# A change to a kernel

A Trainium2 kernel in Tile. Each change is traced through the code before it is run; then its result is given, and at the end why.

## The inputs

From the reference program:

~~~python
kernel_name = 'mk_gps_d1_gnn_r8_d37a01'
~~~

The reference program's inputs, by name, type and shape:

~~~text
x: float32 [6250, 256]
src: int32 [100000]
dst: int32 [100000]
L0_gnn_W_w: float32 [256, 256]
L0_gnn_W_b: float32 [256]
L0_gnn_a_w: float32 [512]
L0_gnn_a_b: float32 [1]
L0_mix_Wq: float32 [256, 256]
L0_mix_Wkv: float32 [512, 256]
L0_mix_Wproj: float32 [256, 256]
L0_mix_bproj: float32 [256]
L0_ffn_router_w: float32 [8, 256]
L0_ffn_w1: float32 [8, 256, 256]
L0_ffn_b1: float32 [8, 256]
L0_ffn_w2: float32 [8, 256, 256]
L0_ffn_b2: float32 [8, 256]
~~~

## The kernel

This version passes the check below. Parts that the changes do not touch are left out, as marked.

~~~python
import struct
from contextlib import ExitStack
import concourse.bass as bass
import concourse.tile as tile
from concourse import mybir
from concourse.masks import make_identity
from concourse._compat import with_exitstack
F32 = mybir.dt.float32
F16 = mybir.dt.float16
BF16 = mybir.dt.bfloat16
I32 = mybir.dt.int32
I16 = mybir.dt.int16
# ... lines 13 to 15 left out
AX = mybir.AxisListType
PSUM = bass.MemoryType.PSUM
DRAM = bass.MemoryType.DRAM
P = 128
N = 6250
D = 256
E = 100000
H = 8
NX = 8
NT = (N + P - 1) // P
NP = NT * P
CH = 17
CAP = CH * P
SLOTS = P * 1024
KB = 0x3C000000
PADSRC = 7000
RW = 516
RF = RW // 2
GR = 4
TILE_GROUPS = [list(range(g, min(g + GR, NT))) for g in range(0, NT, GR)]
def bits_to_float(b):
    return struct.unpack("<f", struct.pack("<I", b))[0]
def rows_of(t):
    return min(P, N - t * P)
@with_exitstack
def gps_kernel(ctx: ExitStack, tc: tile.TileContext, x, src, dst, W_w, W_b, a_w, a_b,
               Wq, Wkv, Wproj, bproj, router_w, w1, b1, w2, b2, out):
    nc = tc.nc
    V, S, G, T, SP = nc.vector, nc.scalar, nc.gpsimd, nc.tensor, nc.sync
    cpool = ctx.enter_context(tc.tile_pool(name="const", bufs=1))
    dpool = ctx.enter_context(tc.tile_pool(name="dram", bufs=1, space=DRAM))
    def const(shape, dt, name):
        return cpool.tile(shape, dt, name=name, tag=name)
    table = dpool.tile([NP, RF], F32, name="table")
    keys_d = dpool.tile([SLOTS], I32, name="keys_d")
    srcs_d = dpool.tile([SLOTS], I16, name="srcs_d")
    x2p_d = [dpool.tile([len(g) * P, D], F32, name=f"x2p_d{i}") for i, g in enumerate(TILE_GROUPS)]
    ident = const([P, P], F32, "ident")
    make_identity(nc, ident)
    ident16 = const([P, P], F16, "ident16")
    V.tensor_copy(ident16, ident)
    ones = const([P, P], F32, "ones")
    V.memset(ones, 1.0)
    ones16 = const([P, P], F16, "ones16")
    V.memset(ones16, 1.0)
    mhalf = const([P, GR], F32, "mhalf")
    V.memset(mhalf, -0.5)
    iota_sc = const([P, P, CH], F16, "iota_sc")
    G.iota(iota_sc, pattern=[[1, P], [0, CH]], base=0, channel_multiplier=0,
           allow_small_or_imprecise_dtypes=True)
    nid = const([P, NT], F32, "nid")
    G.iota(nid, pattern=[[P, NT]], base=0, channel_multiplier=1,
           allow_small_or_imprecise_dtypes=True)
    frd = const([P, NT, 2], F32, "frd")
    frm = const([P, NT, 4], BF16, "frm")
    st_i = const([1, NT + 1], I32, "st_i")
    shift = const([P, 1], F32, "shift")
    w1h = const([P, 2, NX, D], F16, "w1h")
    w1l = const([P, 2, NX, D], F16, "w1l")
    w2h = const([P, 2, NX, D], F16, "w2h")
    w2l = const([P, 2, NX, D], F16, "w2l")
    rwh = const([P, 2, NX], F16, "rwh")
    rwl = const([P, 2, NX], F16, "rwl")
    b1t = const([P, 2, NX], F32, "b1t")
    b2s = const([3 * NX, D], F16, "b2s")
    def split(hi, lo, v):
        S.copy(hi, v)
        V.tensor_tensor(lo, v, hi, op=ALU.subtract)
    with ExitStack() as pro:
        wp = pro.enter_context(tc.tile_pool(name="pro", bufs=1))
        rp = pro.enter_context(tc.tile_pool(name="prot", bufs=2))
        srt_ps = pro.enter_context(tc.tile_pool(name="srtp", bufs=1, space=PSUM))
        pps = pro.enter_context(tc.tile_pool(name="pps", bufs=1, space=PSUM))
        sI = wp.tile([125, 800], I32, name="sI")
        SP.dma_start(out=sI, in_=src.rearrange("(p c) -> p c", p=125))
        dI = wp.tile([125, 800], I32, name="dI")
        S.dma_start(out=dI, in_=dst.rearrange("(p c) -> p c", p=125))
        K0 = wp.tile([P, 1024], F32, name="K0")
        G.memset(K0, bits_to_float(KB | (PADSRC << 13)))
        V.tensor_scalar(sI, sI, 13, KB, op0=ALU.logical_shift_left, op1=ALU.bitwise_or)
        V.tensor_tensor(K0[:125, :800].bitcast(I32), sI, dI, op=ALU.bitwise_or)
        def load_T(dst_h, dst_l, w, rows):
            for r in range(0, rows, P):
                wt = rp.tile([P, D], F32, name="wt", tag="xn")
                SP.dma_start(out=wt, in_=w[r:r + P, :])
                for kc in range(2):
                    p = pps.tile([P, 512], F32, name="p_wt", tag="xt")
                    T.transpose(p[:, :P], wt[:, kc * P:(kc + 1) * P], ident)
                    if dst_l is None:
                        S.copy(dst_h[:, kc, r:r + P], p[:, :P])
                    else:
                        split(dst_h[:, kc, r:r + P], dst_l[:, kc, r:r + P], p[:, :P])
# ... lines 108 to 111 left out
        SP.dma_start(out=we[:, :, :D], in_=W_w.rearrange("(k p) o -> p k o", p=P))
        acol = wp.tile([P, 4], F32, name="acol")
        with nc.allow_non_contiguous_dma(reason="a_w by column"):
            SP.dma_start(out=acol, in_=a_w.rearrange("(j p) -> p j", p=P))
        wwt = wp.tile([P, 2, D], F32, name="wwt")
        load_T_tmp = wwt
        for r in range(2):
            for kc in range(2):
                p = pps.tile([P, 512], F32, name="p_wt", tag="xt")
                T.transpose(p[:, :P], we[:, r, kc * P:(kc + 1) * P], ident)
                S.copy(load_T_tmp[:, kc, r * P:(r + 1) * P], p[:, :P])
        for r in range(2):
            p = pps.tile([P, 512], F32, name="p_wt", tag="xt")
            for kc in range(2):
                T.matmul(p[:, :2], wwt[:, kc, r * P:(r + 1) * P], acol[:, kc::2],
                         start=(kc == 0), stop=(kc == 1))
            S.copy(we[:, r, D:], p[:, :2])
        split(weh, wel, we)
        be = wp.tile([1, NW], F32, name="be")
        SP.dma_start(out=be[:, :D], in_=W_b[None, :])
        bcol = wp.tile([P, 2], F32, name="bcol")
        ab = wp.tile([1, 1], F32, name="ab")
        with nc.allow_non_contiguous_dma(reason="bias by column"):
            SP.dma_start(out=bcol, in_=W_b.rearrange("(k p) -> p k", p=P))
            SP.dma_start(out=ab, in_=a_b[None, :])
        p = pps.tile([P, 512], F32, name="p_wt", tag="xt")
        for kc in range(2):
            T.matmul(p[0:1, :2], bcol[:, kc:kc + 1], acol[:, kc::2], start=(kc == 0), stop=(kc == 1))
        S.copy(be[:, D:], p[0:1, :2])
        V.tensor_tensor(be[:, D + 1:], be[:, D + 1:], ab, op=ALU.add)
        def bias_rows(b, w, name):
# ... lines 143 to 145 left out
            SP.dma_start(out=two[0:1, :], in_=hl[:, 0, :])
            SP.dma_start(out=two[1:2, :], in_=hl[:, 1, :])
# ... lines 148 to 158 left out
        SP.dma_start(out=bp, in_=bproj[None, :])
        bp2 = bias_rows(bp, D, "bp2")
        xT = wp.tile([P, 4, NP], F16, name="xT")
        def load_x(g):
            xt = rp.tile([P, GR, D], F32, name="xt", tag="big")
            full = [t for t in g if rows_of(t) == P]
            if full:
                n = len(full)
                SP.dma_start(out=xt[:, :n, :],
                             in_=x[full[0] * P:(full[0] + n) * P, :].rearrange("(n p) d -> p n d", p=P))
            for i, t in enumerate(g):
                r = rows_of(t)
                if r < P:
                    G.memset(xt[:, i, :], 0.0)
                    SP.dma_start(out=xt[:r, i, :], in_=x[t * P:t * P + r, :])
            return xt
        def mm3(ps, lh, w_h, w_l, last):
            k = 0
            for kc in range(2):
                for a, b in ((lh[kc], w_h), (lh[2 + kc], w_h), (lh[kc], w_l)):
                    T.matmul(ps, a, b[:, kc, :], start=(k == 0), stop=(k == 5 and last))
                    k += 1
        def elu_exp(ps):
            neg_ = rp.tile([P, D], F32, name="eneg")
            S.activation(neg_, ps, AF.Relu, scale=-1.0)
            e_ = rp.tile([P, D], F32, name="eexp")
            S.activation(e_, neg_, AF.Exp, scale=-1.0)
            return e_
        ctx_ps = pps.tile([P, 512], F32, name="ctx_ps", tag="ctx")
        def project(g):
            xt = load_x(g)
            n = len(g)
            st = rp.tile([P, GR, 6], F32, name="bst")
            mv = rp.tile([P, GR, 2], F32, name="bmv")
            rstd = rp.tile([P, GR], F32, name="rstd")
            nmr = rp.tile([P, GR], F32, name="nmr")
            for i in range(n):
                V.bn_stats(st[:, i, :], xt[:, i, :])
                V.bn_aggr(mv[:, i, :], st[:, i, :])
            G.tensor_scalar(rstd[:, :n], mv[:, :n, 1], 1e-5, None, op0=ALU.add)
            G.tensor_tensor(rstd[:, :n], rstd[:, :n], mhalf[:, :n], op=ALU.pow)
            G.tensor_tensor(nmr[:, :n], mv[:, :n, 0], rstd[:, :n], op=ALU.mult)
            G.tensor_scalar(nmr[:, :n], nmr[:, :n], -1.0, None, op0=ALU.mult)
            rt32 = rp.tile([P, GR, RF], F32, name="rt32")
            rt = rt32.bitcast(F16)
            G.memset(rt[:, :, D:D + 2], 1.0)
            for i, t in enumerate(g):
                c0 = t * P
                r = rows_of(t)
                xn = rp.tile([P, D], F32, name="xn", tag="xn")
                S.activation(xn, xt[:, i, :], AF.Identity, scale=rstd[:, i:i + 1], bias=nmr[:, i:i + 1])
                cat = rp.tile([P, 2, D], F16, name="cat", tag="cat")
                S.activation(cat[:, 0, :], xt[:, i, :], AF.Identity, scale=rstd[:, i:i + 1], bias=nmr[:, i:i + 1])
                G.tensor_tensor(cat[:, 1, :], xn, cat[:, 0, :], op=ALU.subtract)
                SP.dma_start(out=xT[:, :, c0:c0 + P], in_=cat.rearrange("p a d -> p (a d)"), transpose=True)
                lh = [xT[:, j, c0:c0 + P] for j in range(4)]
                pw = pps.tile([P, 512], F32, name="p_wh", tag="wh")
                mm3(pw[:, :NW], lh, weh, wel, False)
                T.matmul(pw[:, :NW], ones16[0:2, :], be2, start=False, stop=True)
                w32 = rp.tile([P, NW], F32, name="w32")
                S.copy(w32, pw[:, :NW])
                S.copy(rt[:, i, :D], pw[:, :D])
                G.tensor_tensor(rt[:, i, D + 4:RW], w32[:, :D], rt[:, i, :D], op=ALU.subtract)
                G.tensor_copy(frd[:, t, :], w32[:, D:])
                G.tensor_copy(rt32[:, i, P + 1:P + 2], w32[:, D:D + 1])
# ... lines 224 to 227 left out
                V.scalar_tensor_tensor(k1, pk[:, :D], 0.0, ek, op0=ALU.max, op1=ALU.add)
                v1 = rp.tile([P, D], F32, name="v1", tag="v1")
                S.copy(v1, pk[:, D:])
                for hh in range(2):
                    cs = slice(hh * P, (hh + 1) * P)
                    T.matmul(ctx_ps[:, cs], v1[:r, cs], k1[:r, cs], start=(t == 0 and hh == 0), stop=False)
                T.matmul(ctx_ps[:, 2 * P:2 * P + D], ones[:r, :], k1[:r, :], start=False, stop=(t == NT - 1))
            SP.dma_start(out=table[g[0] * P:(g[0] + n) * P, :].rearrange("(n p) w -> p n w", p=P),
                         in_=rt32[:, :n, :])
        for g in TILE_GROUPS:
            project(g)
        for dh, dl, w in ((w1h, w1l, w1), (w2h, w2l, w2)):
            for e in range(0, NX, 2):
                ws = rp.tile([P, 2, 2, D], F32, name="ws", tag="big")
                for kc in range(2):
                    SP.dma_start(out=ws[:, kc, :, :], in_=w[e:e + 2, kc * P:(kc + 1) * P, :].rearrange("e p f -> p e f"))
                G.tensor_copy(dh[:, :, e:e + 2, :], ws)
                G.tensor_tensor(dl[:, :, e:e + 2, :], ws, dh[:, :, e:e + 2, :], op=ALU.subtract)
        rws = wp.tile([NX, D], F32, name="rws")
        SP.dma_start(out=rws, in_=router_w)
        for kc in range(2):
            p = pps.tile([P, 512], F32, name="p_wt", tag="xt")
            T.transpose(p[:, :NX], rws[:, kc * P:(kc + 1) * P], ident[:NX, :NX])
            split(rwh[:, kc, :], rwl[:, kc, :], p[:, :NX])
        with nc.allow_non_contiguous_dma(reason="b1 by column"):
            for kc in range(2):
                SP.dma_start(out=b1t[:, kc, :], in_=b1[:, kc * P:(kc + 1) * P].rearrange("e p -> p e"))
        b2f = wp.tile([3 * NX, D], F32, name="b2f")
        for j in range(3):
            SP.dma_start(out=b2f[j * NX:(j + 1) * NX, :], in_=b2)
        b2h = wp.tile([3 * NX, D], F16, name="b2h")
        S.copy(b2h, b2f)
        b2l = wp.tile([3 * NX, D], F16, name="b2l")
        V.tensor_tensor(b2l, b2f, b2h, op=ALU.subtract)
        SP.dma_start(out=b2s[0:2 * NX, :], in_=b2h[0:2 * NX, :])
        SP.dma_start(out=b2s[2 * NX:, :], in_=b2l[2 * NX:, :])
        ksum = wp.tile([P, D], F32, name="ksum")
        S.copy(ksum, ctx_ps[:, 2 * P:])
        rks = wp.tile([P, D], F32, name="rks")
        V.tensor_scalar(rks, ksum, 1e-30, None, op0=ALU.max)
        V.reciprocal(rks, rks)
        ctxT = wp.tile([P, 2, P], F32, name="ctxT")
        G.memset(ctxT, 0.0)
        for hh in range(2):
            for j in range(4):
                b = slice(j * 32, (j + 1) * 32)
                c = slice(hh * P + j * 32, hh * P + (j + 1) * 32)
                V.tensor_tensor(ctxT[b, hh, b], ctx_ps[b, c], rks[b, c], op=ALU.mult)
        mph = wp.tile([P, 2, D], F16, name="mph")
        mpl = wp.tile([P, 2, D], F16, name="mpl")
        for hh in range(2):
            p = pps.tile([P, 512], F32, name="p_wt", tag="xt")
            T.matmul(p[:, :D], ctxT[:, hh, :], wpt[:, hh, :], start=True, stop=True)
            split(mph[:, hh, :], mpl[:, hh, :], p[:, :D])
        def mix(gi, g):
            n = len(g)
            xt = load_x(g)
            x2 = rp.tile([P, GR, D], F32, name="x2s")
            den = rp.tile([P, GR, H], F32, name="den")
            qks = []
            for i, t in enumerate(g):
# ... lines 289 to 293 left out
                V.scalar_tensor_tensor(q1, pq[:, :D], 0.0, eq, op0=ALU.max, op1=ALU.add)
                qk = rp.tile([P, D], F32, name="qk", bufs=GR)
                G.tensor_tensor(qk, q1, ksum, op=ALU.mult)
                V.tensor_reduce(den[:, i, :], qk.rearrange("p (h d) -> p h d", h=H), axis=AX.X, op=ALU.add)
                qks.append(qk)
            V.tensor_scalar(den[:, :n, :], den[:, :n, :], 1e-6, None, op0=ALU.max)
            V.reciprocal(den[:, :n, :], den[:, :n, :])
            for i, t in enumerate(g):
                q2 = rp.tile([P, D], F32, name="q2", tag="k1")
                G.tensor_tensor(q2.rearrange("p (h d) -> p h d", h=H), qks[i].rearrange("p (h d) -> p h d", h=H),
                                den[:, i, :].unsqueeze(2).to_broadcast([P, H, D // H]), op=ALU.mult)
                cat = rp.tile([P, 2, D], F16, name="cat", tag="cat")
                S.copy(cat[:, 0, :], q2)
                G.tensor_tensor(cat[:, 1, :], q2, cat[:, 0, :], op=ALU.subtract)
                qT = rp.tile([P, 4, P], F16, name="qT")
                SP.dma_start(out=qT, in_=cat.rearrange("p a d -> p (a d)"), transpose=True)
                po = pps.tile([P, 512], F32, name="p_o", tag="wh")
                mm3(po[:, :D], [qT[:, j, :] for j in range(4)], mph, mpl, False)
                T.matmul(po[:, :D], ones16[0:2, :], bp2, start=False, stop=True)
                V.tensor_tensor(x2[:, i, :], po[:, :D], xt[:, i, :], op=ALU.add)
            SP.dma_start(out=x2p_d[gi].rearrange("(n p) d -> p n d", p=P), in_=x2[:, :n, :])
        for gi, g in enumerate(TILE_GROUPS):
            mix(gi, g)
        with tc.high_priority():
            sgi = wp.tile([P, 8], I32, name="sgi")
            sg = wp.tile([P, 10], F32, name="sg")
            ip = wp.tile([P, 1], I32, name="ip")
            G.iota(ip, pattern=[[0, 1]], base=0, channel_multiplier=1)
            for c in range(7):
                V.tensor_scalar(sgi[:, c:c + 1], ip, c, 3, op0=ALU.logical_shift_right, op1=ALU.bitwise_and)
            V.tensor_scalar(sgi[:, 7:8], ip, 1, None, op0=ALU.bitwise_and)
            V.tensor_copy(sg[:, 0:8], sgi)
            V.tensor_scalar(sg[:, 0:7], sg[:, 0:7], -1.5, None, op0=ALU.add)
            V.tensor_tensor(sg[:, 0:7], sg[:, 0:7], sg[:, 0:7], op=ALU.mult)
            V.tensor_scalar(sg[:, 0:7], sg[:, 0:7], 1.0, None, op0=ALU.is_gt)
            V.tensor_scalar(sg[:, 0:7], sg[:, 0:7], 2.0, -1.0, op0=ALU.mult, op1=ALU.add)
            V.tensor_scalar(sg[:, 8:9], sg[:, 7:8], -2.0, 1.0, op0=ALU.mult, op1=ALU.add)
            V.tensor_scalar(sg[:, 9:10], sg[:, 7:8], 2.0, -1.0, op0=ALU.mult, op1=ALU.add)
            def neg(v, s=-1.0):
                V.tensor_scalar(v, v, s, None, op0=ALU.mult)
            def stage(d, s_, w, in_psum):
                sv = s_.rearrange("p (g two s) -> p g two s", two=2, s=w)
                dv = d.rearrange("p (g two s) -> p g two s", two=2, s=w)
                hi = sv[:, :, 1, :]
                if in_psum:
                    up = rp.tile([P, 512], F32, name="srtu")
                    uv = up.rearrange("p (g s) -> p g s", s=w)
                    S.copy(uv, hi)
                    hi = uv
                V.tensor_tensor(dv[:, :, 0, :], sv[:, :, 0, :], hi, op=ALU.min)
                V.tensor_tensor(dv[:, :, 1, :], sv[:, :, 0, :], hi, op=ALU.max)
            def swap_layout(s_):
                ps = srt_ps.tile([P, 1024], F32, name="srtp", tag="srtp")
                for j in range(8):
                    T.transpose(ps[:, j * P:(j + 1) * P], s_[:, j * P:(j + 1) * P], ident)
                return ps
            cur = rp.tile([P, 1024], F32, name="srt")
            V.tensor_copy(cur, K0)
            for k in range(1, 18):
                b = 1 << (k - 1)
                ps = False
                if k == 1:
                    neg(cur.rearrange("p (g two s) -> p g two s", two=2, s=2)[:, :, 1, :])
                elif k <= 9:
                    neg(cur.rearrange("p (g s) -> p g s", s=4 * b)[:, :, b:3 * b])
                elif k == 10:
                    neg(cur[:, :512], sg[:, 8:9])
                    neg(cur[:, 512:], sg[:, 9:10])
                else:
                    neg(cur, sg[:, k - 11:k - 10])
                if k >= 11:
                    w = 1 << (k - 11)
                    cur = swap_layout(cur)
                    ps = True
                    while w >= 1:
                        d = rp.tile([P, 1024], F32, name="srt")
                        stage(d, cur, w, ps)
                        cur, ps = d, False
                        w //= 2
                    cur = swap_layout(cur)
                    ps = True
                w = 1 << (min(k, 10) - 1)
                while w >= 1:
                    d = rp.tile([P, 1024], F32, name="srt")
                    stage(d, cur, w, ps)
                    cur, ps = d, False
                    w //= 2
            SP.dma_start(out=keys_d.rearrange("(p c) -> p c", p=P), in_=cur.bitcast(I32))
            s32 = wp.tile([P, 1024], I32, name="s32")
            V.tensor_scalar(s32, cur.bitcast(I32), 13, 0x1FFF, op0=ALU.logical_shift_right, op1=ALU.bitwise_and)
            s16 = wp.tile([P, 1024], I16, name="s16")
            V.tensor_copy(s16, s32)
            SP.dma_start(out=srcs_d.rearrange("(p c) -> p c", p=P), in_=s16)
        cnt = wp.tile([P, NT + 1], F32, name="cnt")
        negb = wp.tile([P, NT + 1], F32, name="negb")
        for t in range(NT + 1):
            G.memset(negb[:, t:t + 1], -bits_to_float(KB | (t * P << 13)) if t == 0 else
                     -bits_to_float((KB | (t * P << 13)) - 1))
        for t in range(1, NT + 1):
            sgn = rp.tile([P, 800], BF16, name="sgn")
            S.activation(sgn[:125], K0[:125, :800], AF.Sign, bias=negb[:125, t:t + 1], scale=1.0,
                         accum_out=cnt[:125, t:t + 1])
        V.memset(cnt[:, 0:1], 800.0)
        cps = pps.tile([P, 512], F32, name="cps", tag="xt")
        T.matmul(cps[0:1, :NT + 1], ones[:125, 0:1], cnt[:125, :], start=True, stop=True)
        V.tensor_scalar(st_i, cps[0:1, :NT + 1], -0.5, 0.5 * E, op0=ALU.mult, op1=ALU.add)
        V.tensor_copy(frm[:, :, 0], frd[:, :, 1])
        fra = wp.tile([P, NT], F32, name="fra")
        V.tensor_tensor(fra, frd[:, :, 1], frm[:, :, 0], op=ALU.subtract)
        V.tensor_copy(frm[:, :, 1], fra)
        V.tensor_tensor(fra, fra, frm[:, :, 1], op=ALU.subtract)
        V.tensor_copy(frm[:, :, 2], fra)
        mn = wp.tile([P, 1], F32, name="mn")
        V.tensor_reduce(mn, frd[:, :, 0], axis=AX.X, op=ALU.min)
        p = pps.tile([P, 512], F32, name="p_wt", tag="xt")
        T.transpose(p[0:1, :P], mn, ident)
        mn1 = wp.tile([1, 1], F32, name="mn1")
        V.tensor_reduce(mn1, p[0:1, :P], axis=AX.X, op=ALU.min)
        V.tensor_scalar(mn1, mn1, -1.0, 1.0, op0=ALU.mult, op1=ALU.add)
        p = pps.tile([P, 512], F32, name="p_wt", tag="xt")
        T.matmul(p[:, 0:1], ones[0:1, :], mn1, start=True, stop=True)
        V.tensor_copy(shift, p[:, 0:1])
# ... lines 416 to 629 stand in the diff
def kernel(**inputs):
    import numpy as _np
    import concourse.bacc as _bacc
    import concourse.tile as _tile
    from concourse import mybir as _mybir
    from concourse.bass_utils import run_bass_kernel_spmd as _run
    nc = _bacc.Bacc("TRN2", target_bir_lowering=False, num_devices=1)
    arrays, args = {}, []
    for name in _INS:
        a = _np.ascontiguousarray(inputs[name])
        arrays[f"in_{name}_dram"] = a
        args.append(nc.dram_tensor(f"in_{name}_dram", a.shape, _mybir.dt.from_np(a.dtype), kind="ExternalInput").ap())
    for i, (shape, dtype) in enumerate(_OUTS):
        dt = _mybir.dt.from_np(_np.dtype(dtype))
        args.append(nc.dram_tensor(f"out_{i}_dram", shape, dt, kind="ExternalOutput").ap())
    with _tile.TileContext(nc) as tc:
        gps_kernel(tc, *args)
    r = _run(nc, [arrays], core_ids=[0])
    got = tuple(r.results[0][f"out_{i}_dram"] for i in range(len(_OUTS)))
    return got[0]
~~~

## The check

Each version is built for the chip and then run in the instruction-level simulator with its race detector on. The run must end, and the outputs must be finite and agree with the reference within bounds. A version can fail by a data race, a semaphore race, a deadlock, NaN or inf, wrong values, a read of memory that it has not written, or a refusal by the build. The simulator fills memory that was never written with NaN and refuses most reads of bytes that still belong to an earlier tile. Tile gives a tile its slot at its first write; tiles of one tag take their slots in the order in which the code first writes them, while other ready work may be reordered; a deadlock over slots is found when the kernel is built.

## Change 1, to the kernel above

~~~diff
--- before.py
+++ after.py
@@ -416,214 +416,409 @@
     gp = ctx.enter_context(tc.tile_pool(name="gp", bufs=3))
     mp = ctx.enter_context(tc.tile_pool(name="mp", bufs=2))
     ps1 = ctx.enter_context(tc.tile_pool(name="ps1", bufs=1, space=PSUM))
+    nid_e = const([P, NX], F32, "nid_e")
+    G.iota(nid_e, pattern=[[1, NX]], base=0, channel_multiplier=0, allow_small_or_imprecise_dtypes=True)
+    def row(v):
+        return v.unsqueeze(1).to_broadcast([P, P, CH])
+    A = {}
+    M = {}
+    def keys(t):
+        a = A[t] = {}
+        reg = SP.value_load(st_i[0:1, t:t + 1], min_val=0, max_val=E)
+        key = mp.tile([P, CH], I32, name="key", bufs=3)
+        SP.dma_start(out=key, in_=keys_d[bass.ds(reg, CAP)].rearrange("(p c) -> p c", p=P))
+        a["srow"] = mp.tile([P, CAP], I16, name="srow", bufs=2)
+        SP.dma_start(out=a["srow"], in_=srcs_d[bass.ds(reg, CAP)].partition_broadcast(P))
+        a["x2"] = mp.tile([P, D], F32, name="x2", bufs=4)
+        SP.dma_start(out=a["x2"], in_=x2p_d[t // GR][(t % GR) * P:(t % GR + 1) * P, :])
+        a["key"] = key
+    def index(t):
+        a = A[t]
+        a["di"] = mp.tile([P, CH], I32, name="di", bufs=3)
+        V.tensor_scalar(a["di"], a["key"], 0x1FFF, None, op0=ALU.bitwise_and)
+        si = mp.tile([P, CH], I32, name="si", bufs=2)
+        V.tensor_scalar(si, a["key"], 13, 0x1FFF, op0=ALU.logical_shift_right, op1=ALU.bitwise_and)
+        a["sl"] = mp.tile([P, CH], F16, name="sl", bufs=4)
+        V.tensor_scalar(a["sl"], si, float(-t * P), None, op0=ALU.add)
     def gather(t):
-        reg = SP.value_load(st_i[0:1, t:t + 1], min_val=0, max_val=E)
-        key = mp.tile([P, CH], I32, name="key", bufs=4)
-        SP.dma_start(out=key, in_=keys_d[bass.ds(reg, CAP)].rearrange("(p c) -> p c", p=P))
-        srow = mp.tile([P, CAP], I16, name="srow", bufs=2)
-        SP.dma_start(out=srow, in_=srcs_d[bass.ds(reg, CAP)].partition_broadcast(P))
-        di = mp.tile([P, CH], I32, name="di", bufs=4)
-        V.tensor_scalar(di, key, 0x1FFF, None, op0=ALU.bitwise_and)
-        si = mp.tile([P, CH], I32, name="si", bufs=4)
-        V.tensor_scalar(si, key, 13, 0x1FFF, op0=ALU.logical_shift_right, op1=ALU.bitwise_and)
-        sl = mp.tile([P, CH], F16, name="sl", bufs=4)
-        V.tensor_scalar(sl, si, float(-t * P), None, op0=ALU.add)
-        gt = gp.tile([P, CH, RF], F32, name="gt")
+        a = A[t]
+        a["g32"] = gp.tile([P, CH, RF], F32, name="gt")
+        a["gt"] = a["g32"].bitcast(F16)
+        a["fd"] = a["g32"][:, :, P + 1]
         for c in range(CH):
-            G.indirect_dma_start(out=gt[:, c, :], out_offset=None, in_=table[:, :],
-                                 in_offset=bass.IndirectOffsetOnAxis(ap=di[:, c:c + 1], axis=0))
-        return dict(srow=srow, sl=sl, gt=gt)
-    def attend(t, g):
-        g32, sl = g["gt"], g["sl"]
-        gt = g32.bitcast(F16)
-        row = lambda v: v.unsqueeze(1).to_broadcast([P, P, CH])
-        fd = g32[:, :, P + 1]
-        oh = mp.tile([P, P, CH], F16, name="oh")
-        V.tensor_tensor(oh, iota_sc, row(sl), op=ALU.is_equal)
-        st = mp.tile([P, CAP], BF16, name="st")
-        V.tensor_scalar(st, g["srow"], nid[:, t:t + 1], None, op0=ALU.is_equal)
+            G.indirect_dma_start(out=a["g32"][:, c, :], out_offset=None, in_=table[:, :],
+                                 in_offset=bass.IndirectOffsetOnAxis(ap=a["di"][:, c:c + 1], axis=0))
+    def one_hot(t):
+        a = A[t]
+        a["oh"] = mp.tile([P, P, CH], F16, name="oh")
+        V.tensor_tensor(a["oh"], iota_sc, row(a["sl"]), op=ALU.is_equal)
+        tick()
+        a["st"] = mp.tile([P, CAP], BF16, name="st")
+        V.tensor_scalar(a["st"], a["srow"], nid[:, t:t + 1], None, op0=ALU.is_equal)
+        tick()
+    def seg_max(t):
+        a = A[t]
         fp = mp.tile([P, CH], F16, name="fp")
-        V.tensor_scalar(fp, fd, shift, None, op0=ALU.add)
+        V.tensor_scalar(fp, a["fd"], shift, None, op0=ALU.add)
+        tick()
         mm = mp.tile([P, P, CH], F16, name="mm", bufs=1)
-        V.tensor_tensor(mm, oh, row(fp), op=ALU.mult)
+        V.tensor_tensor(mm, a["oh"], row(fp), op=ALU.mult)
+        tick()
         t8 = mp.tile([P, P, 8], F16, name="t8", bufs=1)
         V.tensor_tensor(t8, mm[:, :, 0:8], mm[:, :, 8:16], op=ALU.max)
+        tick()
         V.tensor_tensor(t8[:, :, 0:4], t8[:, :, 0:4], t8[:, :, 4:8], op=ALU.max)
+        tick()
         V.tensor_tensor(t8[:, :, 0:2], t8[:, :, 0:2], t8[:, :, 2:4], op=ALU.max)
-        tm = mp.tile([P, P], F16, name="tm")
+        tick()
+        tm = a["tm"] = mp.tile([P, P], F16, name="tm")
         V.tensor_tensor(tm.unsqueeze(2), t8[:, :, 0:1], t8[:, :, 1:2], op=ALU.max)
+        tick()
         V.tensor_tensor(tm.unsqueeze(2), tm.unsqueeze(2), mm[:, :, 16:17], op=ALU.max)
-        pm = ps1.tile([P, P], F16, name="pm", tag="sm")
-        T.transpose(pm, tm, ident16)
-        mx = mp.tile([P, 2], F32, name="mx")
-        V.tensor_reduce(mx[:, 0:1], pm, axis=AX.X, op=ALU.max)
-        V.tensor_scalar(mx[:, 0:1], mx[:, 0:1], shift, frd[:, t, 1:2], op0=ALU.subtract, op1=ALU.add)
-        V.scalar_tensor_tensor(frm[:, t, 3:4], mx[:, 0:1], 0.2, mx[:, 0:1], op0=ALU.mult, op1=ALU.max)
-        pl = ps1.tile([P, CH, 4], F32, name="pl", tag="pl")
+        tick()
+    def seg_max_T(t):
+        a = A[t]
+        a["pm"] = ps1.tile([P, P], F16, name="pm", tag="sm")
+        T.transpose(a["pm"], a["tm"], ident16)
+    def seg_shift(t):
+        a = A[t]
+        mx = mp.tile([P, 1], F32, name="mx")
+        V.tensor_reduce(mx, a["pm"], axis=AX.X, op=ALU.max)
+        V.tensor_scalar(mx, mx, shift, frd[:, t, 1:2], op0=ALU.subtract, op1=ALU.add)
+        V.scalar_tensor_tensor(frm[:, t, 3:4], mx, 0.2, mx, op0=ALU.mult, op1=ALU.max)
+    def lookup(t):
+        a = A[t]
+        a["pl"] = ps1.tile([P, CH, 4], F32, name="pl", tag="pl")
         for c in range(CH):
-            T.matmul(pl[:, c, :], st[:, c:CAP:CH], frm[:, t, :], start=True, stop=True)
+            T.matmul(a["pl"][:, c, :], a["st"][:, c:CAP:CH], frm[:, t, :], start=True, stop=True)
+    def score(t):
+        a = A[t]
         z = mp.tile([P, CH], F32, name="z")
-        z3 = mp.tile([P, CH], F32, name="z3")
-        V.tensor_reduce(z, pl[:, :, 0:3], axis=AX.X, op=ALU.add)
-        V.tensor_tensor(z, z, fd, op=ALU.add)
+        V.tensor_reduce(z, a["pl"][:, :, 0:3], axis=AX.X, op=ALU.add)
+        V.tensor_tensor(z, z, a["fd"], op=ALU.add)
         V.scalar_tensor_tensor(z, z, 0.2, z, op0=ALU.mult, op1=ALU.max)
-        V.tensor_tensor(z, z, pl[:, :, 3], op=ALU.subtract)
-        S.activation(z3, z, AF.Exp)
+        V.tensor_tensor(z, z, a["pl"][:, :, 3], op=ALU.subtract)
+        a["ez"] = mp.tile([P, CH], F32, name="ez")
+        S.activation(a["ez"], z, AF.Exp)
+    def weight(t):
+        a = A[t]
         wh = mp.tile([P, CH], F16, name="wh")
-        V.tensor_copy(wh, z3)
-        wl = mp.tile([P, CH], F16, name="wl")
-        V.tensor_tensor(wl, z3, wh, op=ALU.subtract)
-        ah = mp.tile([P, P, CH], F16, name="ah")
-        V.tensor_tensor(ah, oh, row(wh), op=ALU.mult)
-        al = mp.tile([P, P, CH], F16, name="al")
-        V.tensor_tensor(al, oh, row(wl), op=ALU.mult)
-        pg = ps1.tile([P, 512], F32, name="pg", tag="pg", bufs=1)
+        V.tensor_copy(wh, a["ez"])
+        wl = mp.tile([P, CH], F32, name="wl")
+        V.tensor_tensor(wl, a["ez"], wh, op=ALU.subtract)
+        a["ah"] = mp.tile([P, P, CH], F16, name="ah", bufs=1)
+        V.tensor_tensor(a["ah"], a["oh"], row(wh), op=ALU.mult)
+        a["al"] = mp.tile([P, P, CH], F16, name="al", bufs=1)
         for c in range(CH):
-            T.matmul(pg[:, :D + 1], ah[:, :, c], gt[:, c, :D + 1], start=(c == 0), stop=False)
-            T.matmul(pg[:, :D + 1], al[:, :, c], gt[:, c, :D + 1], start=False, stop=False)
-            T.matmul(pg[:, :D], ah[:, :, c], gt[:, c, D + 4:RW], start=False, stop=(c == CH - 1))
-        rd = mp.tile([P, 1], F32, name="rd")
-        V.tensor_scalar(rd, pg[:, D:D + 1], 1e-30, None, op0=ALU.max)
-        V.reciprocal(rd, rd)
-        hp = mp.tile([P, D], F32, name="hp")
-        S.activation(hp, pg[:, :D], AF.Relu, scale=rd)
-        return hp
+            S.activation(a["al"][:, :, c], a["oh"][:, :, c], AF.Copy, scale=wl[:, c:c + 1])
+    def aggregate(t):
+        a = A[t]
+        gt = a["gt"]
+        pg = a["pg"] = ps1.tile([P, 512], F32, name="pg", tag="pg")
+        for c in range(CH):
+            T.matmul(pg[:, :D + 1], a["ah"][:, :, c], gt[:, c, :D + 1], start=(c == 0), stop=False)
+            T.matmul(pg[:, :D], a["ah"][:, :, c], gt[:, c, D + 4:RW], start=False, stop=False)
+        for c in range(CH):
+            T.matmul(pg[:, :D + 1], a["al"][:, :, c], gt[:, c, :D + 1], start=False, stop=(c == CH - 1))
     def rsqrt(v):
         w = v.shape[-1]
         yi = mp.tile([P, w], I32, name="rq_i")
         V.tensor_scalar(yi, v.bitcast(I32), 1, None, op0=ALU.logical_shift_right)
+        yield
         V.tensor_scalar(yi, yi, -1.0, float(0x5F3759DF), op0=ALU.mult, op1=ALU.add)
+        yield
         y = mp.tile([P, w], F32, name="rq_y")
         q = mp.tile([P, w], F32, name="rq_q")
         cur = yi.bitcast(F32)
         for it in range(3):
             V.tensor_tensor(q, cur, cur, op=ALU.mult)
+            yield
             V.tensor_tensor(q, q, v, op=ALU.mult)
+            yield
             V.tensor_scalar(q, q, -0.5, 1.5, op0=ALU.mult, op1=ALU.add)
+            yield
             V.tensor_tensor(v if it == 2 else y, cur, q, op=ALU.mult)
+            yield
             cur = y
-    def moe_in(gi, g, hps):
-        n = len(g)
-        x2 = mp.tile([P, GR, D], F32, name="x2")
-        SP.dma_start(out=x2[:, :n, :], in_=x2p_d[gi].rearrange("(n p) d -> p n d", p=P))
-        bst = mp.tile([P, GR, 6], F32, name="bst2")
-        mv = mp.tile([P, GR, 2], F32, name="mv2")
-        rs = mp.tile([P, GR], F32, name="rs2")
-        nm = mp.tile([P, GR], F32, name="nm2")
-        r1 = mp.tile([P, GR], F32, name="r12")
-        acc = mp.tile([P, GR, D], F32, name="acc")
-        tT = mp.tile([P, 4, GR * P], F16, name="tT")
-        th, tl = tT[:, 0:2, :], tT[:, 2:4, :]
-        lg = mp.tile([P, GR, NX], F32, name="lg")
-        for i in range(n):
-            V.tensor_tensor(x2[:, i, :], x2[:, i, :], hps[i], op=ALU.add)
-            V.bn_stats(bst[:, i, :], x2[:, i, :])
-            V.bn_aggr(mv[:, i, :], bst[:, i, :])
-            V.tensor_scalar(rs[:, i:i + 1], mv[:, i, 1:2], 1e-5, None, op0=ALU.add)
-            rsqrt(rs[:, i:i + 1])
-            V.scalar_tensor_tensor(nm[:, i:i + 1], mv[:, i, 0:1], -1.0, rs[:, i:i + 1], op0=ALU.mult, op1=ALU.mult)
-            tt = mp.tile([P, D], F32, name="tt")
-            V.tensor_scalar(tt, x2[:, i, :], rs[:, i:i + 1], nm[:, i:i + 1], op0=ALU.mult, op1=ALU.add)
-            V.tensor_scalar(r1[:, i:i + 1], rs[:, i:i + 1], 1.0, None, op0=ALU.add)
-            V.tensor_scalar(acc[:, i, :], x2[:, i, :], r1[:, i:i + 1], nm[:, i:i + 1], op0=ALU.mult, op1=ALU.add)
-            cat = mp.tile([P, 2, D], F16, name="cat2")
-            S.activation(cat[:, 0, :], x2[:, i, :], AF.Identity, scale=rs[:, i:i + 1], bias=nm[:, i:i + 1])
-            V.tensor_tensor(cat[:, 1, :], tt, cat[:, 0, :], op=ALU.subtract)
-            SP.dma_start(out=tT[:, :, i * P:(i + 1) * P], in_=cat.rearrange("p a d -> p (a d)"), transpose=True)
-            pr = ps1.tile([P, NX], F32, name="pr", tag="sm")
-            k = 0
-            for kc in range(2):
-                for a, b in ((th, rwh), (tl, rwh), (th, rwl), (tl, rwl)):
-                    T.matmul(pr, a[:, kc, i * P:(i + 1) * P], b[:, kc, :], start=(k == 0), stop=(k == 7))
-                    k += 1
-            V.tensor_copy(lg[:, i, :], pr)
+    def head(t):
+        a = A[t]
+        rd = mp.tile([P, 1], F32, name="rd")
+        V.tensor_scalar(rd, a["pg"][:, D:D + 1], 1e-30, None, op0=ALU.max)
+        V.reciprocal(rd, rd)
+        a["hp"] = mp.tile([P, D], F32, name="hp")
+        S.activation(a["hp"], a["pg"][:, :D], AF.Relu, scale=rd)
+    def norm(t):
+        a = A[t]
+        b, i = where[t]
+        if i == 0:
+            n = len(BATCH[b])
+            M[b] = dict(acc=mp.tile([P, GR, D], F32, name="acc", bufs=3), tT=mp.tile([P, 4, GR * P], F16, name="tT"),
+                        lg=mp.tile([P, GR, NX], F32, name="lg"), n=n)
+        m = M[b]
+        x2 = a["x2"]
+        bst = mp.tile([P, 6], F32, name="bst2")
+        mv = mp.tile([P, 2], F32, name="mv2")
+        rs = mp.tile([P, 1], F32, name="rs2")
+        nm = mp.tile([P, 1], F32, name="nm2")
+        r1 = mp.tile([P, 1], F32, name="r12")
+        V.tensor_tensor(x2, x2, a["hp"], op=ALU.add)
+        yield
+        V.bn_stats(bst, x2)
+        yield
+        V.bn_aggr(mv, bst)
+        yield
+        V.tensor_scalar(rs, mv[:, 1:2], 1e-5, None, op0=ALU.add)
+        yield
+        yield from rsqrt(rs)
+        V.scalar_tensor_tensor(nm, mv[:, 0:1], -1.0, rs, op0=ALU.mult, op1=ALU.mult)
+        yield
+        V.tensor_scalar(r1, rs, 1.0, None, op0=ALU.add)
+        yield
+        tt = mp.tile([P, D], F32, name="tt")
+        V.tensor_scalar(tt, x2, rs, nm, op0=ALU.mult, op1=ALU.add)
+        yield
+        cat = mp.tile([P, 2, D], F16, name="cat2")
+        S.activation(cat[:, 0, :], x2, AF.Identity, scale=rs, bias=nm)
+        V.tensor_scalar(m["acc"][:, i, :], x2, r1, nm, op0=ALU.mult, op1=ALU.add)
+        yield
+        V.tensor_tensor(cat[:, 1, :], tt, cat[:, 0, :], op=ALU.subtract)
+        yield
+        SP.dma_start(out=m["tT"][:, :, i * P:(i + 1) * P], in_=cat.rearrange("p a d -> p (a d)"), transpose=True)
+        del A[t]
+    def route(t):
+        b, i = where[t]
+        m = M[b]
+        tT = m["tT"]
+        pr = ps1.tile([P, NX], F32, name="pr", tag="sm")
+        k = 0
+        for kc in range(2):
+            for j, w in ((kc, rwh), (2 + kc, rwh), (kc, rwl), (2 + kc, rwl)):
+                T.matmul(pr, tT[:, j, i * P:(i + 1) * P], w[:, kc, :], start=(k == 0), stop=(k == 7))
+                k += 1
+        V.tensor_copy(m["lg"][:, i, :], pr)
+    def choose(b):
+        m = M[b]
+        n, lg, acc = m["n"], m["lg"], m["acc"]
         m8 = mp.tile([P, GR, 8], F32, name="m8")
         ix = mp.tile([P, GR, 8], U32, name="ix")
         for i in range(n):
             V.max(m8[:, i, :], lg[:, i, :])
+            yield
             V.max_index(ix[:, i, :], m8[:, i, :], lg[:, i, :])
+            yield
         ixf = mp.tile([P, GR, 2], F32, name="ixf")
         V.tensor_copy(ixf[:, :n, :], ix[:, :n, 0:2])
+        yield
         pe_ = mp.tile([P, GR, 8], F32, name="pe_")
         V.tensor_tensor(pe_[:, :n, :], m8[:, :n, :], m8[:, :n, 0:1].to_broadcast([P, n, 8]), op=ALU.subtract)
+        yield
+        yield "exp"
         S.activation(pe_[:, :n, :], pe_[:, :n, :], AF.Exp)
+        yield
         zs = mp.tile([P, GR, 2], F32, name="zs")
         V.tensor_reduce(zs[:, :n, 0], pe_[:, :n, :], axis=AX.X, op=ALU.add)
+        yield
         V.reciprocal(zs[:, :n, 0], zs[:, :n, 0])
+        yield
         pp = mp.tile([P, GR, 2], F32, name="pp")
         V.tensor_tensor(pp[:, :n, :], pe_[:, :n, 0:2], zs[:, :n, 0:1].to_broadcast([P, n, 2]), op=ALU.mult)
+        yield
         V.tensor_tensor(zs[:, :n, 1], pp[:, :n, 0], pp[:, :n, 1], op=ALU.add)
+        yield
         V.tensor_scalar(zs[:, :n, 1], zs[:, :n, 1], 1e-12, None, op0=ALU.max)
+        yield
         V.reciprocal(zs[:, :n, 1], zs[:, :n, 1])
+        yield
         V.tensor_tensor(pp[:, :n, :], pp[:, :n, :], zs[:, :n, 1:2].to_broadcast([P, n, 2]), op=ALU.mult)
-        cw = mp.tile([P, GR, NX], F32, name="cw")
+        yield
+        cw = m["cw"] = mp.tile([P, GR, NX], F32, name="cw")
         c2 = mp.tile([P, GR, NX], F32, name="c2")
         c3 = mp.tile([P, GR, 3, NX], F16, name="c3")
         for i in range(n):
             V.tensor_scalar(cw[:, i, :], nid_e, ixf[:, i, 0:1], pp[:, i, 0:1], op0=ALU.is_equal, op1=ALU.mult)
+            yield
             V.tensor_scalar(c2[:, i, :], nid_e, ixf[:, i, 1:2], pp[:, i, 1:2], op0=ALU.is_equal, op1=ALU.mult)
+            yield
         V.tensor_tensor(cw[:, :n, :], cw[:, :n, :], c2[:, :n, :], op=ALU.add)
+        yield
         V.tensor_copy(c3[:, :n, 0, :], cw[:, :n, :])
+        yield
         V.tensor_tensor(c3[:, :n, 1, :], cw[:, :n, :], c3[:, :n, 0, :], op=ALU.subtract)
+        yield
         V.tensor_copy(c3[:, :n, 2, :], c3[:, :n, 0, :])
-        for i in range(n):
+        yield
+        m["c3"] = c3
+    def bias2(b):
+        m = M[b]
+        for i in range(m["n"]):
             pc = ps1.tile([3 * NX, P], F16, name="pc", tag="sm")
-            T.transpose(pc, c3[:, i, :, :].rearrange("p a b -> p (a b)"), ident16)
+            T.transpose(pc, m["c3"][:, i, :, :].rearrange("p a b -> p (a b)"), ident16)
             cT = mp.tile([3 * NX, P], F16, name="cT")
             S.copy(cT, pc)
             pb = ps1.tile([P, D], F32, name="pb", tag="pt")
             T.matmul(pb, cT, b2s, start=True, stop=True)
-            V.tensor_tensor(acc[:, i, :], acc[:, i, :], pb, op=ALU.add)
-        return dict(acc=acc, th=th, tl=tl, cw=cw)
-    def moe(gi, g, m):
-        n = len(g)
-        w = n * P
-        acc, th, tl, cw = m["acc"], m["th"], m["tl"], m["cw"]
-        for e in range(NX):
-            hh_, hl_ = [], []
-            for f in range(2):
-                ph = ps1.tile([P, 512], F32, name="ph", tag="ph", bufs=2)
+            V.tensor_tensor(m["acc"][:, i, :], m["acc"][:, i, :], pb, op=ALU.add)
+    def ffn1(u):
+        u["hs"] = []
+        w = u["w"]
+        for f in range(2):
+            ph = ps1.tile([P, 512], F32, name="ph", tag="ph", bufs=2)
+            for b, e, o in u["parts"]:
+                tT = M[b]["tT"]
+                n = M[b]["n"] * P
                 k = 0
                 for kc in range(2):
-                    for a, b in ((w1h, th), (w1h, tl), (w1l, th)):
-                        T.matmul(ph[:, :w], a[:, kc, e, f * P:(f + 1) * P], b[:, kc, :w], start=(k == 0), stop=(k == 5))
+                    for wt_, j in ((w1h, kc), (w1h, 2 + kc), (w1l, kc)):
+                        T.matmul(ph[:, o:o + n], wt_[:, kc, e, f * P:(f + 1) * P], tT[:, j, :n],
+                                 start=(k == 0), stop=(k == 5))
                         k += 1
-                h32 = mp.tile([P, GR * P], F32, name="h32")
-                S.activation(h32[:, :w], ph[:, :w], AF.Gelu, bias=b1t[:, f, e:e + 1])
-                h16 = mp.tile([P, GR * P], F16, name="h16", bufs=4)
-                S.copy(h16[:, :w], h32[:, :w])
-                l16 = mp.tile([P, GR * P], F16, name="l16", bufs=4)
-                V.tensor_tensor(l16[:, :w], h32[:, :w], h16[:, :w], op=ALU.subtract)
-                hh_.append(h16)
-                hl_.append(l16)
-            for i in range(n):
-                c = slice(i * P, (i + 1) * P)
-                py = ps1.tile([P, D], F32, name="py", tag="py", bufs=2)
-                k = 0
-                for f in range(2):
-                    for a, b in ((hh_[f], w2h), (hl_[f], w2h), (hh_[f], w2l)):
-                        T.matmul(py, a[:, c], b[:, f, e, :], start=(k == 0), stop=(k == 5))
-                        k += 1
-                V.scalar_tensor_tensor(acc[:, i, :], py, cw[:, i, e:e + 1], acc[:, i, :], op0=ALU.mult, op1=ALU.add)
-        for i, t in enumerate(g):
-            r = rows_of(t)
-            SP.dma_start(out=out[t * P:t * P + r, :], in_=acc[:r, i, :])
-    nid_e = const([P, NX], F32, "nid_e")
-    G.iota(nid_e, pattern=[[1, NX]], base=0, channel_multiplier=0, allow_small_or_imprecise_dtypes=True)
-    LEAD = 2
-    pend = {t: gather(t) for t in range(LEAD)}
-    prev = None
-    for gi, g in enumerate(TILE_GROUPS):
-        hps = []
-        for t in g:
-            if t + LEAD < NT:
-                pend[t + LEAD] = gather(t + LEAD)
-            hps.append(attend(t, pend.pop(t)))
-        m = moe_in(gi, g, hps)
-        if prev is not None:
-            moe(*prev)
-        prev = (gi, g, m)
-    moe(*prev)
+            h32 = mp.tile([P, GR * P], F32, name="h32")
+            for b, e, o in u["parts"]:
+                n = M[b]["n"] * P
+                S.activation(h32[:, o:o + n], ph[:, o:o + n], AF.Gelu, bias=b1t[:, f, e:e + 1])
+            h16 = mp.tile([P, GR * P], F16, name="h16", bufs=4)
+            S.copy(h16[:, :w], h32[:, :w])
+            u["hs"].append((h32, h16))
+    def split_h(u):
+        w = u["w"]
+        u["ls"] = []
+        for h32, h16 in u["hs"]:
+            l16 = mp.tile([P, GR * P], F16, name="l16", bufs=4)
+            V.tensor_tensor(l16[:, :w], h32[:, :w], h16[:, :w], op=ALU.subtract)
+            tick()
+            u["ls"].append(l16)
+    def ffn2(u, lo, hi):
+        hs, ls = u["hs"], u["ls"]
+        for b, e, i, o in u["rows"][lo:hi]:
+            m = M[b]
+            c = slice(o, o + P)
+            py = ps1.tile([P, D], F32, name="py", tag="py", bufs=2)
+            k = 0
+            for f in range(2):
+                for h_, w in ((hs[f][1], w2h), (ls[f], w2h), (hs[f][1], w2l)):
+                    T.matmul(py, h_[:, c], w[:, f, e, :], start=(k == 0), stop=(k == 5))
+                    k += 1
+            acc = m["acc"]
+            V.scalar_tensor_tensor(acc[:, i, :], py, m["cw"][:, i, e:e + 1], acc[:, i, :], op0=ALU.mult, op1=ALU.add)
+            tick()
+            if e == NX - 1:
+                t = BATCH[b][i]
+                r = rows_of(t)
+                SP.dma_start(out=out[t * P:t * P + r, :], in_=acc[:r, i, :])
+    def take():
+        if not units:
+            return None
+        u = dict(parts=[], rows=[], w=0)
+        while units and u["w"] + M[units[0][0]]["n"] * P <= GR * P:
+            b, e = units.pop(0)
+            n = M[b]["n"]
+            u["parts"].append((b, e, u["w"]))
+            u["rows"] += [(b, e, i, u["w"] + i * P) for i in range(n)]
+            u["w"] += n * P
+        return u
+    sizes = [1, 2] + [4] * 11 + [1, 1]
+    BATCH = []
+    where = {}
+    for n in sizes:
+        t0 = sum(len(q) for q in BATCH)
+        BATCH.append(list(range(t0, t0 + n)))
+        for i in range(n):
+            where[t0 + i] = (len(BATCH) - 1, i)
+    assert sum(sizes) == NT
+    units = []
+    pend = None
+    chosen = None
+    chains = []
+    held = []
+    def tick(k=2):
+        for _ in range(k):
+            for c in list(chains):
+                r = next(c, "end")
+                if r == "end":
+                    chains.remove(c)
+                elif r == "exp":
+                    chains.remove(c)
+                    held.append(c)
+    def flush():
+        while chains:
+            tick()
+    def release():
+        chains.extend(held)
+        held.clear()
+    def ok(t):
+        return 0 <= t < NT
+    with tc.manual_schedule():
+        keys(0)
+        keys(1)
+        index(0)
+        index(1)
+        gather(0)
+        one_hot(0)
+        s_ = 0
+        while True:
+            s_ += 1
+            t = s_ - 1
+            h = t - 1
+            if t >= NT and h >= NT and not units and pend is None and chosen is None:
+                break
+            if ok(s_ + 1):
+                keys(s_ + 1)
+            if ok(s_):
+                gather(s_)
+            b_new, chosen = chosen, None
+            ua = take()
+            if b_new is not None:
+                units += [(b_new, e) for e in range(NX)]
+            ub = take()
+            up = pend
+            if ok(h):
+                head(h)
+                chains.append(norm(h))
+            if b_new is not None:
+                chains.append(choose(b_new))
+            if ua:
+                ffn1(ua)
+            if ok(t):
+                seg_max(t)
+                seg_max_T(t)
+            if ua:
+                split_h(ua)
+            if ok(t):
+                seg_shift(t)
+            if up:
+                ffn2(up, 0, 2)
+            if ok(t):
+                lookup(t)
+                score(t)
+            if b_new is not None:
+                while not held:
+                    tick(1)
+                release()
+                tick(1)
+            if up:
+                ffn2(up, 2, GR)
+            if ok(s_ + 1):
+                index(s_ + 1)
+            if ok(s_):
+                one_hot(s_)
+            if ok(t):
+                weight(t)
+            if ub:
+                ffn1(ub)
+                split_h(ub)
+            if ua:
+                ffn2(ua, 0, GR)
+            flush()
+            if b_new is not None:
+                bias2(b_new)
+            if ok(h):
+                route(h)
+                b, i = where[h]
+                if i == len(BATCH[b]) - 1:
+                    chosen = b
+            if ok(t):
+                aggregate(t)
+            pend = ub
 _INS = ["x", "src", "dst", "L0_gnn_W_w", "L0_gnn_W_b", "L0_gnn_a_w", "L0_gnn_a_b", "L0_mix_Wq", "L0_mix_Wkv",
         "L0_mix_Wproj", "L0_mix_bproj", "L0_ffn_router_w", "L0_ffn_w1", "L0_ffn_b1", "L0_ffn_w2", "L0_ffn_b2"]
 _OUTS = [((N, D), "float32")]
~~~

### Trace

1. Hunk list; the diff is one hunk over the main phase.
- `nid_e` moves up; dicts `A`, `M` replace return values.
- `gather` splits into `keys` (tags key 3, srow 2, x2 4), `index` (di 3, si 2, sl 4) and `gather` (gt 3).
- `attend` splits into `one_hot`, `seg_max`, `seg_max_T`, `seg_shift`, `lookup`, `score`, `weight`, `aggregate`, `head`. Tags ah and al go to bufs=1, wl becomes F32, and al is written by ScalarE per `c`.
- `rsqrt`, `norm` and `choose` become generators that `tick` advances. `acc` has bufs=3; `tT`, `lg`, `cw` keep the pool's 2.
- `route`, `bias2`, `ffn1`, `split_h`, `ffn2`, `take` pack experts into units of up to 512 columns.
- Batches become `[1, 2] + [4] * 11 + [1, 1]`, and the loop runs under `tc.manual_schedule()`.

2. Space. PSUM tags are sm, pl, pg, pt with one bank each, ph with 2 and py with 2: 8 banks, as before. In SBUF, ah and al shrink from 4 x 4352 to 2 x 4352 bytes, x2 from 2 x 4096 to 4 x 1024, and acc grows from 8192 to 12288. Growth is negative overall, so space closes.

3. Are the index and gather tags long-lived enough? At trip s the code runs `keys(s_ + 1)`, `gather(s_)`, later `index(s_ + 1)`, `one_hot(s_)`. `srow(s+1)` takes the slot of `srow(s-1)`, last read by `one_hot(s-1)` in trip s-1. `x2(s+1)` takes the slot of `x2(s-3)`, whose norm ran in trip s-1 and was finished by `flush()`. `gt(s)` takes that of `gt(s-3)`, aggregated in trip s-2. `di(s)` was written in trip s-1, or in the prologue for 0 and 1. All are released earlier in code order.

4. One-buffer tiles. `oh(s)` replaces `oh(s-2)`, last read by `weight(s-2)` in trip s-1; `oh(s-1)` is still held for `weight(t)`, and two slots suffice. `pm` is written in `seg_max_T` and read in `seg_shift`, with no other sm write between, since the generators touch no PSUM. `pg(t)` is written at the end of trip s and read by `head` early in trip s+1, before the next `aggregate`. These hold.

5. Operands. al comes from `S.activation(a["al"][:, :, c], a["oh"][:, :, c], AF.Copy, scale=wl[:, c:c + 1])`. The Trainium skill's page "ScalarE: Activation LUTs" allows a per-partition pointer scale, and `wl` is F32, [P, 1] per column. All 17 columns are written before `aggregate` reads them. Splitting the `pg` sum into two loops keeps one `start` at c=0 and one `stop` at the last al matmul; every column up to D+1 is reached by the first matmul. Values agree.

6. Several groups in one ph bank: for a batch of n=1, `take` packs four parts at offsets 0, 128, 256, 384, each with `start=(k == 0)`. The page "PSUM — Partial Sum Buffer" says the first matmul of a group clears bits over the bank, not data. Each group completes its six matmuls before the next begins, so nothing still accumulating is lost.

7. Generators. In `choose`, `yield "exp"` moves the chain to `held`; `while not held: tick(1)` ends because the chain reaches it, and `release()` returns it. `m["cw"]` and `m["c3"]` exist after `flush()`, before `bias2`. The first unit of a batch goes out as `ub`, and its `ffn2` runs a trip later as `up`, after `cw` is written and `bias2` has run. `del A[t]` comes after every use of that tile.

8. Batch timing. Tile h is normed at trip h+2. A batch whose last tile is L gets `chosen` at the end of trip L+2 and `b_new` at L+3. `ua = take()` runs before the units are added and `ub` after. First trips: batch 0 has b_new at 3, ub e0-3; trip 4 ua e4-7. Batch 1 (L=2): trip 5 e0-1, trip 6 e2-5, trip 7 e6-7. `tT(2)` is first written in trip 5, in the slot of `tT(0)`, last read in trip 4. It closes.

9. Middle batches of four: e0 at L+3, then two per trip, e7 as `ua` at L+7. `tT(b+2)` is first written at trip L+7, when its first tile L+5 is normed. `ffn1(ua)` stands after `chains.append(norm(h))` but before any tick, so the last read of `tT(b)` is coded before the DMA that writes `tT(b+2)`. The margin is zero, yet sufficient. `acc(b+3)` comes at L+11, well after e7. `cw(b+2)` likewise.

10. Does the same margin survive the tail? Batch 11 is tiles 39-42, batch 12 is 43-46, batch 13 is 47, batch 14 is 48. Batch 12 has b_new at trip 49. Its units: trip 49 ub e0; trip 50 e1, e2; trip 51 e3, e4; trip 52 e5, e6; trip 53 e7. `take` cannot merge these because n=4 already fills 512 columns, and batches 13 and 14 queue behind them in `units`.

11. tT slots in the tail. `tT(13)` is first written at trip 49 (h=47), in the slot of `tT(11)`, whose e7 is `ua` of trip 49: fine. `tT(14)` is first written at trip 50 (h=48), in the slot of `tT(12)`, since the tile is `tT=mp.tile([P, 4, GR * P], F16, name="tT")` with two slots. `tT(12)` is still read by `ffn1` of e3 through e7 in trips 51 to 53. The write is `SP.dma_start(out=m["tT"][:, :, i * P:(i + 1) * P], ..., transpose=True)` in trip 50.

12. Could those reads run before that write? In code order `route(48)` at the end of trip 50 reads `tT(14)` on TensorE, and the e3 matmuls follow it on the same engine. The DMA waits for TensorE to finish e7 of batch 12, while TensorE stands at `route(48)` waiting for the DMA. That is a cycle. Only reordering `route(48)` behind trip 53 would escape it. The loop stands under `with tc.manual_schedule():`, and the hand-placed `tick` calls suggest that the written order is kept.

13. A second instance: `cw(14)`, written by `choose(14)` in trip 51, takes the slot of `cw(12)`, which `ffn2` reads until trip 53. `acc(14)` takes that of `acc(11)`, finished at the end of trip 49, with its output DMA: fine.

14. Weighing. Values, operands, space and the steady state hold. The tail of single-tile batches gives `tT` three live batches (12, 13, 14) over two slots, and in written order the third write precedes the release it needs. The remaining doubt is whether the manual schedule keeps written order, which the printed lines do not define. The forecast is a slot deadlock found at the build.

Verdict before the run: it deadlocks (chance of passing: 13 in 100).

### Result

The version deadlocked.

~~~text
DeadlockException: Deadlock detected!
Tile tT_23024 (needed by I-23179, InstDmaTransposeAnt from kernel.py::586) is waiting for a slot of tag 'tT' (without tag= or offset=, a tile's tag is its name) of pool 'mp' (bufs=2); all of that tag's slots are held by tT_21236, tT_22666.
If the tiles on a line above must be live at the same time, raise bufs= for their tag or give some of them another tag.
  line 840, in kernel: with _tile.TileContext(nc) as tc:
~~~

## Trying a fix

Steps 11 and 12 found this: tT_23024 is batch 14's tile, awaited by the transposing DMA I-23179 at line 586; tT_21236 and tT_22666 are those of batches 12 and 13. Step 13's `cw` has the same shortage, so both tags need three slots.

~~~diff
--- before.py
+++ after.py
@@ -553,5 +553,5 @@
         if i == 0:
             n = len(BATCH[b])
-            M[b] = dict(acc=mp.tile([P, GR, D], F32, name="acc", bufs=3), tT=mp.tile([P, 4, GR * P], F16, name="tT"),
+            M[b] = dict(acc=mp.tile([P, GR, D], F32, name="acc", bufs=3), tT=mp.tile([P, 4, GR * P], F16, name="tT", bufs=3),
                         lg=mp.tile([P, GR, NX], F32, name="lg"), n=n)
         m = M[b]
@@ -632,5 +632,5 @@
         V.tensor_tensor(pp[:, :n, :], pp[:, :n, :], zs[:, :n, 1:2].to_broadcast([P, n, 2]), op=ALU.mult)
         yield
-        cw = m["cw"] = mp.tile([P, GR, NX], F32, name="cw")
+        cw = m["cw"] = mp.tile([P, GR, NX], F32, name="cw", bufs=3)
         c2 = mp.tile([P, GR, NX], F32, name="c2")
         c3 = mp.tile([P, GR, 3, NX], F16, name="c3")
~~~

With three slots, `tT(14)` and `cw(14)` replace those of batch 11, whose last reads are coded in trip 49, before the writes in trips 50 and 51. The cost is 4096 plus 128 bytes per partition, under the 8704 that one-buffer `ah` and `al` free. `acc` already has three slots, and `lg` and `c3` die early enough. The main risk is a fault hidden behind the build's stop, in values or races. Chance of passing: 85 in 100.

The patched version passed the check.

The run confirms that three slots for `tT` and `cw` fit, and that no race or wrong value lay behind the deadlock; the patched version was not run on a chip. The patch cures the fault and gives up nothing of the change but 4224 bytes per partition. The `tT` edit was not run without the `cw` edit, so the need for the `cw` edit rests on the count in step 13.

## Why change 1 failed

A new tile of a tag whose slots are all held waits for a release. When the order that is kept puts that release behind work that waits for the new tile, neither can go on. With `sizes = [1, 2] + [4] * 11 + [1, 1]` and two slots, `tT(14)` comes to this: its DMA waits for the last read of `tT(12)`, and `route(48)`, which waits for that DMA, stands before that read on TensorE. Before the change, `moe(*prev)` ran one group behind `moe_in` and was coded before the next group's `moe_in`, so only two `tT` were ever live.

On a chip. The build stops while the instructions are being ordered, so no program exists and nothing reaches a chip.

The trace in hindsight. Step 11 decided it, with step 12 closing the cycle through `route(48)`; steps 8, 9 and 10 hold. Step 12 leaned on the reading that `tc.manual_schedule()` keeps written order, since its definition is not printed; the result agrees with that reading. Its way out, moving `route(48)`, would not be enough with `choose(14)` left on VectorE ahead of the accumulates of batch 12. Step 13's `cw` fault was never reported: the build stopped at `tT` first, and the patched version gives both tags three slots. The values of steps 5 and 6, which the failure left open, agree with the reference in the patched version.

To carry over. When a hand-ordered pipeline gets batches of unequal size, count the live tiles of each per-batch tag wherever small batches arrive faster than the queue of a full batch drains, as at the tail here, and compare that count with `bufs`. Where the count is larger, see whether the release of the slot stands behind work that waits for the new tile: if it does, the build deadlocks, and if not, the new tile only waits.
